# A change to a kernel

A Trainium2 kernel in raw Bass. Each change is traced through the code before it is run; then its result is given, and at the end why.

## The inputs

From the reference program:

~~~python
kernel_name = 'mk_cond_resid_d2_seqx_r8_f7ff6c'
~~~

The reference program's inputs, by name, type and shape:

~~~text
x: float32 [128, 32, 512]
itok_B_78_3631: int32 [128]
itok_B_2_6: int32 [128]
L0_cond_log_dt: float32 [32]
L0_cond_C: float32 [32, 64, 2]
L0_cond_log_A_real: float32 [32, 64]
L0_cond_A_imag: float32 [32, 64]
L0_cond_D: float32 [32]
L1_cond_W_gate: float32 [1376, 512]
L1_cond_W_up: float32 [1376, 512]
L1_cond_W_down: float32 [512, 1376]
L1_cond_A_gate: float32 [1, 16, 16, 512]
L1_cond_B_gate: float32 [1, 16, 1376, 16]
L1_cond_A_up: float32 [1, 16, 16, 512]
L1_cond_B_up: float32 [1, 16, 1376, 16]
L1_cond_A_down: float32 [1, 16, 16, 1376]
L1_cond_B_down: float32 [1, 16, 512, 16]
~~~

## The kernel

This version passes the check below. Parts that the changes do not touch are left out, as marked.

~~~python
from contextlib import ExitStack
import concourse.bass as bass
from concourse import mybir
F32 = mybir.dt.float32
F16 = mybir.dt.float16
I32 = mybir.dt.int32
ALU = mybir.AluOpType
ACT = mybir.ActivationFunctionType
P = 128
NB, NH, NL = 128, 32, 512
NST = 64
FF = 1376
R = 16
NAD = 16
KL = NL // P
FT = (FF + P - 1) // P
FLAST = FF - (FT - 1) * P
FH0 = 6 * P
FH1 = FF - FH0
FHS = [FH0, FH1]
CA, CC = 16, 32
KROW = NL + P
NW = 2 * KL * FF + FT * NL
WD0 = 2 * KL * FF
WCH = WD0 // NH
TB = 8
NT = NB // TB
TOK = TB * NH
Q = TOK // P
assert WD0 % NH == 0 and WCH <= NL
S_X, S_W, S_T, S_ACT, S_T2 = 8.0, 256.0, 4.0, 4.0, 2.0
G_SCALE = S_X * S_W
O_SCALE = S_ACT * S_W
assert S_T * S_W == 0.5 * G_SCALE and S_T2 * S_W == 0.5 * O_SCALE
TWO_PI = 6.283185307179586
PI_HI = 6.28125
PI_LO = TWO_PI - PI_HI
INV_HI = 0.15915493667125702
INV_LO = 1 / TWO_PI - INV_HI
TURN = 6.283185
LN2 = 0.6931471805599453
LN2_HI = 0.693145751953125
LN2_LO = LN2 - LN2_HI
MAGIC = 12582912.0
EXP_C = [1 / 5040, 1 / 720, 1 / 120, 1 / 24, 1 / 6, 0.5, 1.0, 1.0]
NLA = 2 * KL * R * NAD // 4
NLB = FF // 2
OFF_B = 4 * NLA
OFF_AD = OFF_B + 8 * NLB
NLD = 4 * FT * R
OFF_BD = OFF_AD + 4 * NLD
def build(nc, xt, wall, lora, par, dvec, length, adapter, out):
    ctx = ExitStack()
    with ctx:
        def sb(name, shape, dt):
            return ctx.enter_context(nc.sbuf_tensor(name, shape, dt))
        def sem(name):
            return ctx.enter_context(nc.semaphore(name))
        krev = nc.dram_tensor("krev", [NH, KROW], F32, kind="Internal").ap()
        a_scr = nc.dram_tensor("a_scr", [NAD, P, 2, 2 * KL * R], F16, kind="Internal").ap()
        b_scr = nc.dram_tensor("b_scr", [NAD, 3, R, 2, FF], F16, kind="Internal").ap()
        ad_scr = nc.dram_tensor("ad_scr", [NAD, P, 2, FT * R], F16, kind="Internal").ap()
        bd_scr = nc.dram_tensor("bd_scr", [NAD, 2, R, 2, NL], F16, kind="Internal").ap()
        w_hi = sb("w_hi", [P, NW], F16)
        w_lo = sb("w_lo", [P, NW], F16)
        x1 = sb("x1", [P, KL, NH, NB], F32)
        up_lora = sb("up_lora", [P, 4 * 2 * FF], F16)
# ... lines 68 to 74 left out
        wring = sb("wring", [P, 4, NL], F32)
# ... lines 76 to 96 left out
        NE = CA + CC + 1
        NX = NH * NE
        def tmp(i, n0, shape):
            n = 1
            for s in shape:
                n *= s
            v = wf[i][:, n0:n0 + n]
            if len(shape) == 2:
                v = v.rearrange("p (a b) -> p a b", a=shape[0])
            return v
# ... lines 107 to 118 left out
        lags = wf[1][:, at1:at1 + NE]
        ioti = wf[1][:, at1 + 64:at1 + 64 + KL * NB]
        leni = wf[1][:, at1 + 64 + KL * NB:at1 + 64 + KL * NB + NB].bitcast(I32)
        lenf = wf[1][:, at1 + 64 + KL * NB + NB:at1 + 64 + KL * NB + 2 * NB]
        at1 += 64 + KL * NB + 2 * NB
        zrow = wf[1][0:NH, at1:at1 + P]
        onehot = wf[1][0:1, at1 + P:at1 + P + CA]
# ... lines 126 to 128 left out
        def col(n=NH):
            s0[0] += n
            assert small0 + s0[0] <= NW // 2
            return wf[1][:, small0 + s0[0] - n:small0 + s0[0]]
        params = col(5 * NH)
# ... lines 134 to 137 left out
        a_re, d_re, d_im, e_re, e_im, w_re, w_im, den, ct_re, ct_im, u1, u2, coef_p, coef_q = \
            [col() for _ in range(14)]
        ps = ctx.enter_context(nc.psum_tensor("ps", [P, 8, 512], F32))
        s_par = sem("s_par")
        s_x = sem("s_x")
        s_pool = sem("s_pool")
        s_v = sem("s_v")
        s_a = sem("s_a")
        s_k = sem("s_k")
        s_kd = sem("s_kd")
        assert FT % 2 == 1
        HB = 4
        HT = 8
        SPLIT, SPLIT_FIRST = ((1, 3), 5), ((4, 6), 7)
        AD_AT = 6
        SPLIT_AT = {2: (0, 1), 3: (2,), 4: (3, 4), 5: (5,), 6: (6,), 7: (7, 8), 8: (9,), 9: (10,)}
        BD_AT = (2, 6)
        assert NH // HT * 2 == 8
        s_s = [sem(f"s_s{i}") for i in range(HB)]
        s_r = sem("s_r")
        s_w = [sem(f"s_w{i}") for i in range(HB)]
        s_y = sem("s_y")
        s_ym = sem("s_ym")
        s_x1 = sem("s_x1")
        s_wh = sem("s_wh")
        s_wl = sem("s_wl")
        s_ai = [sem(f"s_ai{i}") for i in range(4)]
        s_ah0 = sem("s_ah0")
        s_al0 = sem("s_al0")
        s_as = sem("s_as")
        s_bi = [sem(f"s_bi{i}") for i in range(2)]
# ... lines 169 to 197 left out
        s_al = sem("s_al")
# ... lines 199 to 206 left out
        def wait(eng, s, v):
            if not isinstance(v, int) or v > 0:
                eng.wait_ge(s, v)
        block = ctx.enter_context(nc.Block())
        NPAR = 4
        def parts(flat, n):
            return flat[:, 0:2 * n].bitcast(F32), flat[:, 2 * n:3 * n], flat[:, 3 * n:4 * n]
        def piece_a(i):
            return parts(up_lora[:, 2 * FF * i:2 * FF * (i + 1)], NLA)
        def piece_b(blk):
            return parts(up_lora[:, 2 * FF * blk:2 * FF * (blk + 1)], NLB)
        def piece_ad():
            return parts(ad_buf[:].rearrange("p b e k r -> p (b e k r)"), NLD)
        def piece_bd():
            return parts(down_lora[:, :], NL)
        V_STEP = {}
        V_KSB = [0]
        G_STEP = {"exp": 22, "mag": 23, "fac2": 24}
        def vector_part_a(dve, v):
            n = [0]
            def step(ins, name=None):
                n[0] += 1
                ins.then_inc(s_v, 1)
                dve.wait_ge(s_v, n[0])
                if name:
                    V_STEP[name] = n[0]
            def exp_poly(x, k, r, p, o):
                step(v.tensor_scalar(k, x, 1 / LN2, -125.0, ALU.mult, ALU.max))
                step(v.tensor_scalar(k, k, 126.0, MAGIC, ALU.min, ALU.add))
                step(v.tensor_scalar(k, k, MAGIC, None, ALU.subtract))
                step(v.scalar_tensor_tensor(r, k, -LN2_HI, x, ALU.mult, ALU.add))
                step(v.scalar_tensor_tensor(r, k, -LN2_LO, r, ALU.mult, ALU.add))
                step(v.tensor_scalar(p, r, EXP_C[0], None, ALU.mult))
                for c in EXP_C[1:-1]:
                    step(v.scalar_tensor_tensor(p, p, c, r, ALU.add, ALU.mult))
                step(v.tensor_scalar(o.bitcast(I32), k, 127.0, 8388608.0, ALU.add, ALU.mult))
                step(v.scalar_tensor_tensor(o, p, 1.0, o, ALU.add, ALU.mult))
            def bc(x, m):
                return x.unsqueeze(2).to_broadcast([x.shape[0], NH, m])
# ... lines 246 to 281 left out
            step(v.tensor_tensor(u2, e_re, a_im, ALU.mult))
            step(v.tensor_tensor(u1, u1, u2, ALU.subtract))
            step(v.tensor_tensor(w_im, u1, den, ALU.mult))
            step(v.tensor_tensor(u1, c_re, w_re, ALU.mult))
            step(v.tensor_tensor(u2, c_im, w_im, ALU.mult))
            step(v.tensor_tensor(ct_re, u1, u2, ALU.subtract))
            step(v.tensor_tensor(u1, c_re, w_im, ALU.mult))
            step(v.tensor_tensor(u2, c_im, w_re, ALU.mult))
# ... lines 290 to 298 left out
            step(v.tensor_tensor(g1, g1, mag_t[:, :, FAC1], ALU.mult), "factors")
            step(v.tensor_copy(lenf, leni))
            step(v.tensor_tensor(mask, lenf.unsqueeze(1).to_broadcast([P, KL, NB]),
                                 ioti.rearrange("p (k b) -> p k b", k=KL), ALU.is_gt))
            step(v.memset(pair_sel[:], 0.0))
            for b in range(4):
                step(v.memset(pair_sel[32 * b:32 * b + 32, b % 2:b % 2 + 1], 1.0))
            dve.wait_ge(s_k, 1)
            step(v.tensor_copy(ksb[0:CA, 0:16].rearrange("p h c -> p (h c)"), ps[0:CA, 4, :]))
            V_KSB[0] = n[0]
        @block.vector
        def _(dve):
            v = nc.vector
            vector_part_a(dve, v)
            def head(h, j):
                dve.wait_ge(s_y, h + 1)
                v.tensor_tensor(ym[:, j % 2, :], ps[:, j % 2, :], mask.rearrange("p k b -> p (k b)"),
                                ALU.mult).then_inc(s_ym, 1)
                dve.wait_ge(s_wh, h + 1)
                v.scalar_tensor_tensor(w_lo[:, bass.ds(h * WCH, WCH)], wring[:, j % HB, 0:WCH], S_W,
                                       w_hi[:, bass.ds(h * WCH, WCH)], ALU.mult, ALU.subtract).then_inc(s_wl, 1)
                xs = x1[:, :, bass.ds(h, 1), :].rearrange("p k a b -> p k (a b)")
                dve.wait_ge(s_ym, h + 1)
                v.tensor_tensor(xs, xs, ym[:, j % 2, :].rearrange("p (k b) -> p k b", k=KL),
                                ALU.add).then_inc(s_x1, 1)
            def piece_b_lo(g, blk):
                raw, hi, lo = piece_b(blk)
                dve.wait_ge(s_bh, g * 2 + blk + 1)
                v.scalar_tensor_tensor(lo, raw, S_W, hi, ALU.mult, ALU.subtract).then_inc(s_bl, 1)
            def piece_ad_lo(g):
                raw, hi, lo = piece_ad()
                dve.wait_ge(s_adh, g + 1)
                v.scalar_tensor_tensor(lo, raw, S_W, hi, ALU.mult, ALU.subtract).then_inc(s_adl, 1)
            def heads(g, first):
                b_at, ad_at = SPLIT_FIRST if first else SPLIT
                for j in range(HT):
                    head(g * HT + j, j)
                    if j in b_at:
                        piece_b_lo(g, b_at.index(j))
                    if j == ad_at:
                        piece_ad_lo(g)
# ... lines 340 to 344 left out
            def stage_lo(t, par):
                dve.wait_ge(s_xh, t + 1)
                for k in range(KL):
                    v.scalar_tensor_tensor(xstage[:, par, 1, k].rearrange("p b h -> p h b"),
                                           x1[:, k, :, bass.ds(t * TB, TB)], S_X,
                                           xstage[:, par, 0, k].rearrange("p b h -> p h b"),
                                           ALU.mult, ALU.subtract).then_inc(s_xl, 1)
            def lora_pairs(t):
                dve.wait_ge(s_ta, t + 1)
# ... lines 354 to 363 left out
                v.scalar_tensor_tensor(val[:, :, 1, :], sel[:], 1.0, val[:, :, 0, :], ALU.mult,
                                       ALU.subtract).then_inc(s_val, 1)
                dve.wait_ge(s_val, t * 3 + 3)
                wait(dve, s_tp, t)
# ... lines 368 to 370 left out
            def lora_down(t):
                dve.wait_ge(s_d, (t + 1) * FT)
                wait(dve, s_t2p, t)
                for b in range(4):
                    rows = slice(32 * b, 32 * b + 32)
                    v.tensor_scalar(t2[rows, :, 2 * R * b:2 * R * b + R], ps[rows, 4:6, R * b:R * b + R],
                                    S_T2 / O_SCALE, None, ALU.mult).then_inc(s_t2h, 1)
                dve.wait_ge(s_t2h, (t + 1) * 4)
                for b in range(4):
                    rows = slice(32 * b, 32 * b + 32)
                    v.scalar_tensor_tensor(t2[rows, :, 2 * R * b + R:2 * R * (b + 1)],
                                           ps[rows, 4:6, R * b:R * b + R], S_T2 / O_SCALE,
                                           t2[rows, :, 2 * R * b:2 * R * b + R],
                                           ALU.mult, ALU.subtract).then_inc(s_t2, 1)
            def down_turned(t):
                dve.wait_ge(s_t2p, t + 1)
                wait(dve, s_acc, t)
                v.tensor_copy(t2a[:], ps[:, 6, 0:P].bitcast(F16).rearrange("p (q n) -> p q n", q=Q))\
                    .then_inc(s_t2a, 1)
            def evacuate(t):
                dve.wait_ge(s_acc, t + 1)
                wait(dve, s_out, t * 16)
                v.tensor_scalar(out_sb[:, 1, :], ps[:, 3, :], 1 / O_SCALE, None, ALU.mult).then_inc(s_ev1, 1)
            def block_act(t, par, m):
                n = t * FT + m
                turn = (par + m) % 2
                rows = slice(0, min(P, FF - m * P))
                dve.wait_ge(s_sg, n + 1)
                v.scalar_tensor_tensor(af[rows, turn], ps[rows, turn, TOK:2 * TOK], S_ACT / G_SCALE,
                                       sg[rows, turn], ALU.mult, ALU.mult).then_inc(s_af, 1)
                dve.wait_ge(s_ah, n + 1)
                v.tensor_tensor(act_hl[rows, m, 1], af[rows, turn], act_hl[rows, m, 0],
                                ALU.subtract).then_inc(s_al, 1)
            def piece_bd_lo(i):
                raw, hi, lo = piece_bd()
                dve.wait_ge(s_bdh, i + 1)
                v.scalar_tensor_tensor(lo, raw, S_W, hi, ALU.mult, ALU.subtract).then_inc(s_bdl, 1)
            def down_lo(m):
                dve.wait_ge(s_wh, NH + m + 1)
                v.scalar_tensor_tensor(w_lo[:, WD0 + m * NL:WD0 + (m + 1) * NL], wring[:, m % HB, :], S_W,
                                       w_hi[:, WD0 + m * NL:WD0 + (m + 1) * NL], ALU.mult,
                                       ALU.subtract).then_inc(s_wl, 1)
            def tile(t, par, first, last):
                for m in range(FT):
                    block_act(t, par, m)
                    if first and m in BD_AT:
                        piece_bd_lo(BD_AT.index(m))
                    for d in SPLIT_AT.get(m, ()) if first else ():
                        down_lo(d)
                    if m == 0 and not first:
                        lora_down(t - 1)
                    if m == 1 and not first:
                        down_turned(t - 1)
                    if m == 2 and not first:
                        evacuate(t - 1)
                    if m == 3 and not last:
                        stage_lo(t + 1, 1 - par)
                    if m == 6 and not last:
                        lora_pairs(t + 1)
            stage_lo(0, 0)
            lora_pairs(0)
            tile(0, 0, True, False)
            with dve.Fori(0, (NT - 2) // 2) as g:
                tile(g * 2 + 1, 1, False, False)
# ... lines 435 to 438 left out
            evacuate(NT - 1)
        @block.scalar
        def _(act):
            s = nc.scalar
            def piece_a_hi(i):
                raw, hi, _ = piece_a(i)
                act.wait_ge(s_ai[i], 16)
                s.activation(hi, raw, ACT.Copy, scale=S_W).then_inc(s_ah0, 1)
                act.wait_ge(s_ah0, 2 * i + 1)
                s.activation(raw, raw, ACT.Copy, scale=S_W).then_inc(s_ah0, 1)
            def piece_b_hi(g, blk, first):
                raw, hi, _ = piece_b(blk)
                act.wait_ge(s_bi[blk], 16 * (g + 1))
                if not first:
                    act.wait_ge(s_bs[blk], 16 * 3 * g)
                s.activation(hi, raw, ACT.Copy, scale=S_W).then_inc(s_bh, 1)
            def piece_ad_hi(g, first):
                raw, hi, _ = piece_ad()
                act.wait_ge(s_adi, 16 * (g + 1))
                if not first:
                    act.wait_ge(s_ads, 16 * 2 * g)
                s.activation(hi, raw, ACT.Copy, scale=S_W).then_inc(s_adh, 1)
            top, low = slice(0, NST), slice(NST, 2 * NST)
            act.wait_ge(s_pool, 14)
            act.wait_ge(s_v, V_STEP["theta"])
            s.activation(sin_t[:, :, 0:CA + 1], theta[:, :, 0:CA + 1], ACT.Sin, scale=-TURN).then_inc(s_a, 1)
            act.wait_ge(s_v, V_STEP["abs_1"])
            s.activation(cos_t[:, :, 0:CA + 1], abs_t[:, :, 0:CA + 1], ACT.Sin, bias=half_pi[:, 0:1],
                         scale=-TURN).then_inc(s_a, 1)
            s.activation(sin_t[low, :, FAC2], theta[low, :, FAC2], ACT.Sin, scale=-TURN).then_inc(s_a, 1)
            act.wait_ge(s_v, V_STEP["abs_2"])
            s.activation(sin_t[top, :, FAC2], abs_t[top, :, FAC2], ACT.Sin, bias=half_pi[top, 0:1],
                         scale=-TURN).then_inc(s_a, 1)
            act.wait_ge(s_g, G_STEP["mag"])
            s.activation(mag_t, mag_t, ACT.Exp).then_inc(s_a, 1)
            for i in range(4):
                piece_a_hi(i)
            def head(g, j, first):
                h = g * HT + j
                act.wait_ge(s_s[j % HB], 16 * (2 * g + j // HB + 1))
                if not first:
                    act.wait_ge(s_y, h - 1)
                s.activation(toep[:, j % 2, :], s_ring[:, j % HB, ::-1], ACT.Copy).then_inc(s_r, 1)
                act.wait_ge(s_w[j % HB], 16 * (2 * g + j // HB + 1))
                s.activation(w_hi[:, bass.ds(h * WCH, WCH)], wring[:, j % HB, 0:WCH], ACT.Copy, scale=S_W)\
                    .then_inc(s_wh, 1)
            def heads(g, first):
                b_at, ad_at = SPLIT_FIRST if first else SPLIT
                for j in range(HT):
                    head(g, j, first and j < 2)
                    if j in b_at:
                        piece_b_hi(g, b_at.index(j), first)
                    if j == ad_at:
                        piece_ad_hi(g, first)
            act.wait_ge(s_k, 1)
            s.activation(ksb[0:CA, 16:32].rearrange("p h c -> p (h c)"), ps[0:CA, 5, :], ACT.Copy).then_inc(s_a, 1)
            act.wait_ge(s_kd, 32)
            heads(0, True)
            with act.Fori(1, NH // HT) as g:
                heads(g, False)
            def stage_hi_first():
                for h0, h1 in ((0, NH - HT), (NH - HT, NH)):
                    act.wait_ge(s_x1, h1)
                    last = s.activation(xstage[:, 0, 0, :, :, h0:h1].rearrange("p k b h -> p k h b"),
                                        x1[:, :, h0:h1, 0:TB], ACT.Copy, scale=S_X)
                last.then_inc(s_xh, 1)
            def stage_hi(t, par):
                wait(act, s_acc, t - 1)
                s.activation(xstage[:, par, 0].rearrange("p k b h -> p k h b"),
                             x1[:, :, :, bass.ds(t * TB, TB)], ACT.Copy, scale=S_X).then_inc(s_xh, 1)
            def pairs_turned(t, par):
                act.wait_ge(s_tp, t + 1)
                wait(act, s_gu, (t - 1) * FT)
                s.activation(t_mov[0:3 * 2 * R, par].rearrange("p g q n -> p (g q n)"),
                             ps[0:3 * 2 * R, 6, 0:2 * P].bitcast(F16), ACT.Copy).then_inc(s_tm, 1)
            def evacuate(t):
                act.wait_ge(s_acc, t + 1)
                wait(act, s_out, t * 16)
                s.activation(out_sb[:, 0, :], ps[:, 2, :], ACT.Copy, scale=1 / O_SCALE).then_inc(s_ev0, 1)
            def block_act(t, par, m):
                n = t * FT + m
                turn = (par + m) % 2
                rows = slice(0, min(P, FF - m * P))
                act.wait_ge(s_gu, n + 1)
                wait(act, s_af, n - 1)
                s.activation(sg[rows, turn], ps[rows, turn, 0:TOK], ACT.Silu, scale=1 / G_SCALE).then_inc(s_sg, 1)
                act.wait_ge(s_af, n + 1)
                wait(act, s_d, n + 1 - FT)
                s.activation(act_hl[rows, m, 0], af[rows, turn], ACT.Copy).then_inc(s_ah, 1)
            def piece_bd_hi(i):
                raw, hi, _ = piece_bd()
                act.wait_ge(s_bdi, 16 * (i + 1))
                wait(act, s_bds, 16 * 4 * i)
                s.activation(hi, raw, ACT.Copy, scale=S_W).then_inc(s_bdh, 1)
            def down_hi(m):
                act.wait_ge(s_w[m % HB], 16 * (NH // HB + m // HB + 1))
                s.activation(w_hi[:, WD0 + m * NL:WD0 + (m + 1) * NL], wring[:, m % HB, :], ACT.Copy,
                             scale=S_W).then_inc(s_wh, 1)
            def tile(t, par, first, last):
                for m in range(FT):
                    block_act(t, par, m)
                    if first and m in BD_AT:
                        piece_bd_hi(BD_AT.index(m))
                    for d in SPLIT_AT.get(m, ()) if first else ():
                        down_hi(d)
                    if m == 2 and not first:
                        evacuate(t - 1)
                    if m == 3 and not last:
                        stage_hi(t + 1, 1 - par)
                    if m == 8 and not last:
                        pairs_turned(t + 1, 1 - par)
            stage_hi_first()
            pairs_turned(0, 0)
            tile(0, 0, True, False)
            with act.Fori(0, (NT - 2) // 2) as g:
                tile(g * 2 + 1, 1, False, False)
                tile(g * 2 + 2, 0, False, False)
            tile(NT - 1, 1, False, True)
            evacuate(NT - 1)
        @block.tensor
        def _(pe):
            mm = nc.tensor.matmul
            pe.wait_ge(s_v, V_STEP["factors"])
            pe.wait_ge(s_g, G_STEP["fac2"])
            for h in range(NH):
                c0 = CC * (h % 16)
                mm(ps[0:CA, 4 + h // 16, c0:c0 + CC], g1[:, h, :], fac2[:, h, :],
                   start=(h % 16 == 0), stop=False, skip_group_check=True)
            for i in range(2):
# ... lines 568 to 570 left out
            def head(h, j, first):
                pe.wait_ge(s_r, h + 1)
                if not first:
                    pe.wait_ge(s_ym, h - 1)
                for lk in range(KL):
                    for mk in range(lk + 1):
                        last = mm(ps[:, j % 2, lk * P:(lk + 1) * P], toep[:, j % 2, (lk - mk) * P:(lk - mk + 1) * P],
                                  x1[:, mk, bass.ds(h, 1), :].rearrange("p a b -> p (a b)"),
                                  start=(mk == 0), stop=(mk == lk))
                last.then_inc(s_y, 1)
            pe.wait_ge(s_x, 16 * (NH // HB))
            for j in range(HB):
                head(j, j, j < 2)
            with pe.Fori(1, NH // HB) as g:
                for j in range(HB):
                    head(g * HB + j, j, False)
            def lora_a(t, par):
                if not (isinstance(t, int) and t == 0):
                    pe.wait_ge(s_xl, (t + 1) * KL)
                pe.wait_ge(s_ga, 16 * TB * (t + 1))
                wait(pe, s_tt, t * 2)
                if isinstance(t, int) and t == 0:
                    pe.wait_ge(s_wl, NH)
                for q in range(Q):
                    for k in range(KL):
                        if isinstance(t, int) and t == 0:
                            pe.wait_ge(s_xl, k + 1)
                        for xe, ae in ((0, 0), (0, 1), (1, 0)):
                            last = mm(ps[:, 7, q * P:(q + 1) * P],
                                      xstage[:, par, xe, k, 4 * q:4 * q + 4, :].rearrange("p b h -> p (b h)"),
                                      a_buf[:, 4 * q:4 * q + 4, ae, k, :],
                                      start=(k == 0 and xe == 0 and ae == 0), stop=(k == KL - 1 and xe == 1))
                last.then_inc(s_ta, 1)
            def turn_pairs(t):
                pe.wait_ge(s_tt, (t + 1) * 2)
                wait(pe, s_t2a, t - 1)
                for g in range(2):
                    for q in range(Q):
                        last = nc.tensor.transpose(ps[0:3 * 2 * R, 6, (g * Q + q) * 64:(g * Q + q) * 64 + 64].bitcast(F16),
                                                   tt[:, q * 2 + g].rearrange("p j n -> p (j n)"), ident[:])
                last.then_inc(s_tp, 1)
            def gate_up(t, par, m, between=None):
                n = t * FT + m
                turn = (par + m) % 2
                f = min(P, FF - m * P)
                wait(pe, s_af, n - 1)
                half = 1 if m * P >= FH0 else 0
                fo = m * P - half * FH0
                for g in range(2):
                    o = ps[0:f, turn, g * TOK:(g + 1) * TOK]
                    for k in range(KL):
                        c0 = (g * KL + k) * FF + m * P
                        for we, xe in ((0, 0), (0, 1), (1, 0)):
                            w = (w_hi, w_lo)[we]
                            mm(o, w[:, c0:c0 + f], xstage[:, par, xe, k].rearrange("p b h -> p (b h)"),
                               start=(k == 0 and we == 0 and xe == 0), stop=False)
                    if m == 0 and g == 0:
                        if between is not None:
                            between()
                        pe.wait_ge(s_tm, t + 1)
                    if g == 0 and m * P in (0, FH0):
                        pe.wait_ge(s_gb[half], 16 * TB * (t + 1))
                    for j in range(4):
                        last = mm(ps[0:f, turn, g * TOK + 64 * j:g * TOK + 64 * j + 64],
                                  b_half[half][0:3 * 2 * R, j, g, fo:fo + f],
                                  t_mov[0:3 * 2 * R, par, g, j // 2, 64 * (j % 2):64 * (j % 2) + 64],
                                  start=False, stop=(j == 3))
                last.then_inc(s_gu, 1)
            def down(t, m):
                kf = min(P, FF - m * P)
                pe.wait_ge(s_al, t * FT + m + 1)
                if isinstance(t, int) and t == 0:
                    pe.wait_ge(s_wl, NH + m + 1)
                if m == 0:
                    pe.wait_ge(s_gad, 16 * TB * (t + 1))
                    wait(pe, s_ev0, t)
                    wait(pe, s_ev1, t)
                    wait(pe, s_t2, t * 4)
                for q in range(Q):
                    w = slice(WD0 + m * NL, WD0 + (m + 1) * NL)
                    for ae, we in ((0, 0), (0, 1), (1, 0)):
                        a = act_hl[0:kf, m, ae, q * P:(q + 1) * P]
                        first = m == 0 and ae == 0 and we == 0
                        mm(ps[:, 2 + q, :], a, (w_hi, w_lo)[we][0:kf, w], start=first, stop=False)
                        last = mm(ps[:, 4 + q, 0:4 * R], a, ad_buf[0:kf, 4 * q:4 * q + 4, we, m, :],
                                  start=first, stop=(m == FT - 1 and ae == 1))
                last.then_inc(s_d, 1)
            def turn_down(t):
                pe.wait_ge(s_t2, (t + 1) * 4)
                wait(pe, s_tm, t + 1)
                for q in range(Q):
                    last = nc.tensor.transpose(ps[:, 6, q * 64:q * 64 + 64].bitcast(F16), t2[:, q, :], ident[:])
                last.then_inc(s_t2p, 1)
            def finish(t, par):
                pe.wait_ge(s_t2a, t + 1)
                pe.wait_ge(s_gbd, 16 * TB * (t + 1))
                for q in range(Q):
                    for e in range(2):
                        mm(ps[:, 2 + q, :], t2a[:, q, :], bd_buf[:, q, e, :], start=False, stop=False)
                    for k in range(KL):
                        for e in range(2):
                            last = mm(ps[:, 2 + q, k * P:(k + 1) * P], xstage[:, par, e, k, 4 * q:4 * q + 4, :].rearrange("p b h -> p (b h)"),
                                      ident_x[:], start=False, stop=(k == KL - 1 and e == 1))
                last.then_inc(s_acc, 1)
            def tile(t, par, first, last):
                for m in range(FT):
                    gate_up(t, par, m, (lambda: turn_pairs(0)) if first and m == 0 else None)
                    if not first:
                        if m == 0:
                            down(t - 1, FT - 1)
                        if m == 1:
                            turn_down(t - 1)
                        if m == 2:
                            finish(t - 1, 1 - par)
                    if m == 6 and not last:
                        lora_a(t + 1, 1 - par)
                    if m == 8 and not last:
                        turn_pairs(t + 1)
                    for d in (DOWN_AT_0 if first else DOWN_AT).get(m, ()):
                        down(t, d)
            DOWN_AT_0 = {8: (0, 1, 2, 3, 4), 9: (5, 6, 7), 10: (8, 9)}
            DOWN_AT = {4: (0, 1, 2), 5: (3, 4), 6: (5,), 7: (6,), 8: (7,), 9: (8,), 10: (9,)}
            lora_a(0, 0)
            tile(0, 0, True, False)
            with pe.Fori(0, (NT - 2) // 2) as g:
                tile(g * 2 + 1, 1, False, False)
                tile(g * 2 + 2, 0, False, False)
            tile(NT - 1, 1, False, True)
            down(NT - 1, FT - 1)
            turn_down(NT - 1)
            finish(NT - 1, 1)
        @block.sync
        def _(sp):
            sp.dma_start(params, par).then_inc(s_par, 16)
            sp.dma_start(dval, dvec.unsqueeze(0)).then_inc(s_par, 16)
            sp.dma_start(leni, length.partition_broadcast(P)).then_inc(s_par, 16)
            sp.dma_start(adapter_sb[:], adapter).then_inc(s_par, 16)
            for i in range(4):
                sp.dma_start(piece_a(i)[0], lora[:, NLA * i:NLA * (i + 1)]).then_inc(s_ai[i], 16)
            for q in range(NH // HB):
                sp.dma_start(x1[:, :, q * HB:(q + 1) * HB, :],
                             xt[:, q].rearrange("p k (h b) -> p k h b", h=HB)).then_inc(s_x, 16)
            def indices(t):
                return [sp.value_load(adapter_sb[:, bass.ds(t * TB + j, 1)], min_val=0, max_val=NAD - 1)
                        for j in range(TB)]
            def fetch_a(t, idx):
                wait(sp, s_ta, t)
                for j, a in enumerate(idx):
                    sp.dma_start(a_buf[:, j].rearrange("p e k n -> p e (k n)"),
                                 a_scr[bass.ds(a, 1)].squeeze(0)).then_inc(s_ga, 16)
            def strip_load(h, slot, first):
                if not first:
                    sp.wait_ge(s_r, h - HB + 1)
                sp.dma_start(s_ring[:, slot, :], strip(h)).then_inc(s_s[slot], 16)
            def weight_load(h, slot, first):
                if not first:
                    sp.wait_ge(s_wl, h - HB + 1)
                sp.dma_start(wring[:, slot, 0:WCH], wall[:, bass.ds(h * WCH, WCH)]).then_inc(s_w[slot], 16)
            def strip(h):
                return bass.AP(krev.tensor, h * KROW, [[1, P], [1, NL]])
            def load_b(g, blk, first):
                src = lora[:, bass.ds(g * NLB + OFF_B + 4 * NLB * blk, NLB)]
                if not first:
                    sp.wait_ge(s_bl, g * 2 + blk - 1)
                sp.dma_start(piece_b(blk)[0], src).then_inc(s_bi[blk], 16)
            def store_b(g, blk):
                _, hi, lo = piece_b(blk)
                col = g * NLB
                sp.wait_ge(s_bl, g * 2 + blk + 1)
                for e, src in ((2, lo), (1, hi), (0, hi)):
                    dst = bass.AP(b_scr.tensor, col + (24 * blk + e) * R * 2 * FF,
                                  [[3 * R * 2 * FF, 8], [2 * FF, R], [1, NLB]])
                    sp.dma_start(dst, src).then_inc(s_bs[blk], 16)
            def load_ad(g, first):
                src = lora[:, bass.ds(g * NLD + OFF_AD, NLD)]
                if not first:
                    sp.wait_ge(s_adl, g)
                sp.dma_start(piece_ad()[0], src).then_inc(s_adi, 16)
            def store_ad(g):
                _, hi, lo = piece_ad()
                row = g * (4 * P * 2 * FT * R)
                sp.wait_ge(s_adl, g + 1)
                for e, src in ((1, lo), (0, hi)):
                    dst = bass.AP(ad_scr.tensor, row + e * FT * R, [[2 * FT * R, P], [P * 2 * FT * R, 4], [1, FT * R]])
                    sp.dma_start(dst, src.rearrange("p (a n) -> p a n", a=4)).then_inc(s_ads, 16)
            def store_a():
                for i in range(4):
                    sp.wait_ge(s_al0, i + 1)
                    for e, src in enumerate(piece_a(i)[1:]):
                        sp.dma_start(a_scr[4 * i:4 * i + 4, :, e, :].rearrange("a p n -> p a n"),
                                     src.rearrange("p (a n) -> p a n", a=4)).then_inc(s_as, 16)
# ... lines 762 to 780 left out
            sp.wait_ge(s_pool, 1)
            sp.dma_start(krev[:, NL:KROW], zrow).then_inc(s_kd, 16)
            sp.wait_ge(s_par, 16 * NPAR)
            adapters = indices(0)
            sp.wait_ge(s_v, V_KSB[0])
            sp.wait_ge(s_a, 6)
            sp.dma_start(krev[:, 0:NL].rearrange("h (a c) -> a h c", a=CA), ksb[0:CA]).then_inc(s_kd, 16)
            sp.wait_ge(s_kd, 32)
            heads(0, True)
# ... lines 790 to 796 left out
            def fetch_b(t, idx, half, prev):
                if prev:
                    sp.wait_ge(s_gu, (t - 1) * FT + (FH0 // P if half == 0 else FT))
                f0 = FH0 * half
                for j, a in enumerate(idx):
                    r0 = 3 * R * (j % 2)
                    sp.dma_start(b_half[half][r0:r0 + 3 * R, j // 2],
                                 b_scr[bass.ds(a, 1), :, :, :, f0:f0 + FHS[half]]
                                 .rearrange("a e r g f -> (a e r) g f")).then_inc(s_gb[half], 16)
            def fetch_ad(t, idx, prev):
                if prev:
                    sp.wait_ge(s_d, t * FT)
                else:
                    sp.wait_ge(s_ads, 16 * 2 * 4)
                for j, a in enumerate(idx):
                    sp.dma_start(ad_buf[:, j].rearrange("p e k n -> p e (k n)"),
                                 ad_scr[bass.ds(a, 1)].squeeze(0)).then_inc(s_gad, 16)
            def fetch_bd(t, idx, prev):
                if prev:
                    sp.wait_ge(s_acc, t)
                else:
                    sp.wait_ge(s_bds, 16 * 4 * 2)
                for j, a in enumerate(idx):
                    r0 = 2 * R * (j % 4)
                    sp.dma_start(bd_buf[r0:r0 + 2 * R, j // 4],
                                 bd_scr[bass.ds(a, 1)].rearrange("a e r g f -> (a e r) g f")).then_inc(s_gbd, 16)
            def load_down(m):
                sp.wait_ge(s_wl, NH + m + 1 - HB)
                sp.dma_start(wring[:, m % HB, :], wall[:, WD0 + m * NL:WD0 + (m + 1) * NL])\
                    .then_inc(s_w[m % HB], 16)
            def store(t):
                sp.wait_ge(s_ev0, t + 1)
                sp.wait_ge(s_ev1, t + 1)
                sp.dma_start(out[bass.ds(t * TOK, TOK), :].rearrange("(q p) n -> p q n", q=Q), out_sb[:])\
                    .then_inc(s_out, 16)
            fetch_b(0, adapters, 0, False)
            store_ad(NH // HT - 1)
            for m in range(HB):
                load_down(m)
            fetch_b(0, adapters, 1, False)
            second = indices(1)
            fetch_a(1, second)
            for m in range(HB, 7):
                load_down(m)
            fetch_ad(0, adapters, False)
            for m in range(7, FT):
                load_down(m)
            fetch_b(1, second, 0, True)
            fetch_bd(0, adapters, False)
            fetch_b(1, second, 1, True)
            fetch_ad(1, second, True)
            fetch_bd(1, second, True)
            with sp.Fori(2, NT) as t:
                idx = indices(t)
                store(t - 2)
                fetch_a(t, idx)
                fetch_b(t, idx, 0, True)
                fetch_b(t, idx, 1, True)
                fetch_ad(t, idx, True)
                fetch_bd(t, idx, True)
            store(NT - 2)
            store(NT - 1)
            sp.wait_ge(s_out, 16 * NT)
        @block.gpsimd
        def _(pool):
            g = nc.gpsimd
# ... lines 863 to 867 left out
            g.memset(lags[:, STEP:STEP + 1], 1.0).then_inc(s_pool, 1)
            g.iota(ioti.rearrange("p (k b) -> p k b", k=KL), [[P, KL], [0, NB]], base=0, channel_multiplier=1,
                   allow_small_or_imprecise_dtypes=True).then_inc(s_pool, 1)
            g.memset(onehot, 0.0).then_inc(s_pool, 1)
# ... lines 872 to 882 left out
            def step(ins):
                steps[0] += 1
                ins.then_inc(s_g, 1)
                pool.wait_ge(s_g, steps[0])
# ... lines 887 to 898 left out
            step(g.tensor_tensor(eg_o, eg_p, eg_o, ALU.mult))
            assert steps[0] == G_STEP["exp"], steps
            step(g.tensor_tensor(mag_t, d_re.unsqueeze(2).to_broadcast([P, NH, NE]),
                                 lags.unsqueeze(1).to_broadcast([P, NH, NE]), ALU.mult))
            pool.wait_ge(s_a, 5)
            step(g.tensor_tensor(fac2, mag_t[:, :, FAC2], sin_t[:, :, FAC2], ALU.mult))
            for i in range(4):
                raw, hi, lo = piece_a(i)
                pool.wait_ge(s_ah0, 2 * (i + 1))
                g.tensor_tensor(lo, raw, hi, ALU.subtract).then_inc(s_al0, 1)
            pool.wait_ge(s_y, NH)
            for i in range(2):
                wait(pool, s_bds, 16 * 4 * i)
                pool.dma_start(piece_bd()[0], lora[:, OFF_BD + i * NL:OFF_BD + (i + 1) * NL]).then_inc(s_bdi, 16)
                pool.wait_ge(s_bdl, i + 1)
                _, hi, lo = piece_bd()
                for d in range(2):
                    for e, src in enumerate((hi, lo)):
                        pool.dma_start(bd_scr[8 * i:8 * i + 8, d, :, e, :], src).then_inc(s_bds, 16)
def kernel(x, itok_B_78_3631, itok_B_2_6, L0_cond_log_dt, L0_cond_C, L0_cond_log_A_real, L0_cond_A_imag, L0_cond_D,
           L1_cond_W_gate, L1_cond_W_up, L1_cond_W_down, L1_cond_A_gate, L1_cond_B_gate, L1_cond_A_up,
           L1_cond_B_up, L1_cond_A_down, L1_cond_B_down):
    import numpy as np
    import concourse.bacc as bacc
    from concourse.bass_utils import run_bass_kernel_spmd
    def arr(a):
        return np.asarray(a)
    xt = arr(x).transpose(2, 1, 0).reshape(KL, P, NH // 4, 4 * NB).transpose(1, 2, 0, 3)
    wall = np.zeros((P, NW), np.float32)
    for g, w in enumerate((L1_cond_W_gate, L1_cond_W_up)):
        wall[:, g * KL * FF:(g + 1) * KL * FF] = arr(w).T.reshape(KL, P, FF).transpose(1, 0, 2).reshape(P, KL * FF)
    wd = np.zeros((FT * P, NL), np.float32)
    wd[:FF] = arr(L1_cond_W_down).T
    wall[:, WD0:] = wd.reshape(FT, P, NL).transpose(1, 0, 2).reshape(P, FT * NL)
    a_gu = np.stack([arr(L1_cond_A_gate)[0], arr(L1_cond_A_up)[0]])
    a_gu = a_gu.reshape(2, NAD, R, KL, P).transpose(4, 1, 3, 0, 2).reshape(P, 4, NLA)
    parts = [a_gu[:, i] for i in range(4)]
    b_t = [arr(b)[0].transpose(0, 2, 1).reshape(NAD * R, FF) for b in (L1_cond_B_gate, L1_cond_B_up)]
    parts += [b_t[gu][blk * P:(blk + 1) * P] for blk in range(2) for gu in range(2)]
    ad = np.zeros((NAD, R, FT * P), np.float32)
    ad[:, :, :FF] = arr(L1_cond_A_down)[0]
    ad = ad.reshape(NAD, R, FT, P).transpose(3, 0, 2, 1).reshape(P, 4, 4 * FT * R)
    bd = arr(L1_cond_B_down)[0].transpose(0, 2, 1).reshape(2, P, NL)
    parts += [ad[:, i] for i in range(4)] + [bd[0], bd[1]]
    c = arr(L0_cond_C)
    par = [np.broadcast_to(arr(L0_cond_log_dt), (NST, NH)), arr(L0_cond_log_A_real).T, arr(L0_cond_A_imag).T,
           c[:, :, 0].T, c[:, :, 1].T]
    par = np.tile(np.concatenate(par, axis=1), (2, 1))
    ins = {
        "xt": xt, "wall": wall, "lora": np.concatenate(parts, axis=1),
        "par": par, "dvec": arr(L0_cond_D),
        "length": arr(itok_B_78_3631), "adapter": arr(itok_B_2_6).reshape(1, NB),
    }
    nc = bacc.Bacc("TRN2", target_bir_lowering=False, num_devices=1)
    arrays, aps = {}, {}
    for name, a in ins.items():
        a = np.ascontiguousarray(a)
        arrays[name] = a
        aps[name] = nc.dram_tensor(name, a.shape, mybir.dt.from_np(a.dtype), kind="ExternalInput").ap()
    y = nc.dram_tensor("y", (NB * NH, NL), F32, kind="ExternalOutput").ap()
    build(nc, out=y, **aps)
    r = run_bass_kernel_spmd(nc, [arrays], core_ids=[0])
    return r.results[0]["y"].reshape(NB, NH, NL)
~~~

## The check

Each version is built for the chip and then run in the instruction-level simulator with its race detector on. The run must end, and the outputs must be finite and agree with the reference within bounds. A version can fail by a data race, a semaphore race, a deadlock, NaN or inf, wrong values, a read of memory that it has not written, or a refusal by the build. The simulator fills memory that was never written with NaN and refuses most reads of bytes that still belong to an earlier tile.

## Change 1, to the kernel above

~~~diff
--- before.py
+++ after.py
@@ -22,12 +22,17 @@
 KROW = NL + P
 NW = 2 * KL * FF + FT * NL
 WD0 = 2 * KL * FF
-WCH = WD0 // NH
+WM = 2 * KL * P
+EARLY = 8
+WCH = EARLY * WM // NH
+LATE = [(c, min(NL, WD0 - c)) for c in range(EARLY * WM, WD0, NL)]
+N_GU = len(LATE)
+LATE += [(WD0 + m * NL, NL) for m in range(FT)]
 TB = 8
 NT = NB // TB
 TOK = TB * NH
 Q = TOK // P
-assert WD0 % NH == 0 and WCH <= NL
+assert EARLY * WM % NH == 0 and WCH <= NL
 S_X, S_W, S_T, S_ACT, S_T2 = 8.0, 256.0, 4.0, 4.0, 2.0
 G_SCALE = S_X * S_W
 O_SCALE = S_ACT * S_W
@@ -150,7 +155,9 @@
         HT = 8
         SPLIT, SPLIT_FIRST = ((1, 3), 5), ((4, 6), 7)
         AD_AT = 6
-        SPLIT_AT = {2: (0, 1), 3: (2,), 4: (3, 4), 5: (5,), 6: (6,), 7: (7, 8), 8: (9,), 9: (10,)}
+        SPLIT_AT = {1: (0,), 2: (1, 2), 3: (3,), 4: (4, 5), 5: (6, 7), 6: (8,), 7: (9, 10), 8: (11, 12), 9: (13, 14),
+                    10: (15, 16)}
+        assert sorted(i for c in SPLIT_AT.values() for i in c) == list(range(len(LATE)))
         BD_AT = (2, 6)
         assert NH // HT * 2 == 8
         s_s = [sem(f"s_s{i}") for i in range(HB)]
@@ -311,12 +318,12 @@
             v = nc.vector
             vector_part_a(dve, v)
             def head(h, j):
+                dve.wait_ge(s_wh, h + 1)
+                v.scalar_tensor_tensor(w_lo[:, bass.ds(h * WCH, WCH)], wring[:, j % HB, 0:WCH], S_W,
+                                       w_hi[:, bass.ds(h * WCH, WCH)], ALU.mult, ALU.subtract).then_inc(s_wl, 1)
                 dve.wait_ge(s_y, h + 1)
                 v.tensor_tensor(ym[:, j % 2, :], ps[:, j % 2, :], mask.rearrange("p k b -> p (k b)"),
                                 ALU.mult).then_inc(s_ym, 1)
-                dve.wait_ge(s_wh, h + 1)
-                v.scalar_tensor_tensor(w_lo[:, bass.ds(h * WCH, WCH)], wring[:, j % HB, 0:WCH], S_W,
-                                       w_hi[:, bass.ds(h * WCH, WCH)], ALU.mult, ALU.subtract).then_inc(s_wl, 1)
                 xs = x1[:, :, bass.ds(h, 1), :].rearrange("p k a b -> p k (a b)")
                 dve.wait_ge(s_ym, h + 1)
                 v.tensor_tensor(xs, xs, ym[:, j % 2, :].rearrange("p (k b) -> p k b", k=KL),
@@ -405,10 +412,10 @@
                 raw, hi, lo = piece_bd()
                 dve.wait_ge(s_bdh, i + 1)
                 v.scalar_tensor_tensor(lo, raw, S_W, hi, ALU.mult, ALU.subtract).then_inc(s_bdl, 1)
-            def down_lo(m):
-                dve.wait_ge(s_wh, NH + m + 1)
-                v.scalar_tensor_tensor(w_lo[:, WD0 + m * NL:WD0 + (m + 1) * NL], wring[:, m % HB, :], S_W,
-                                       w_hi[:, WD0 + m * NL:WD0 + (m + 1) * NL], ALU.mult,
+            def late_lo(i):
+                c0, n = LATE[i]
+                dve.wait_ge(s_wh, NH + i + 1)
+                v.scalar_tensor_tensor(w_lo[:, c0:c0 + n], wring[:, i % HB, 0:n], S_W, w_hi[:, c0:c0 + n], ALU.mult,
                                        ALU.subtract).then_inc(s_wl, 1)
             def tile(t, par, first, last):
                 for m in range(FT):
@@ -416,7 +423,7 @@
                     if first and m in BD_AT:
                         piece_bd_lo(BD_AT.index(m))
                     for d in SPLIT_AT.get(m, ()) if first else ():
-                        down_lo(d)
+                        late_lo(d)
                     if m == 0 and not first:
                         lora_down(t - 1)
                     if m == 1 and not first:
@@ -530,17 +537,17 @@
                 act.wait_ge(s_bdi, 16 * (i + 1))
                 wait(act, s_bds, 16 * 4 * i)
                 s.activation(hi, raw, ACT.Copy, scale=S_W).then_inc(s_bdh, 1)
-            def down_hi(m):
-                act.wait_ge(s_w[m % HB], 16 * (NH // HB + m // HB + 1))
-                s.activation(w_hi[:, WD0 + m * NL:WD0 + (m + 1) * NL], wring[:, m % HB, :], ACT.Copy,
-                             scale=S_W).then_inc(s_wh, 1)
+            def late_hi(i):
+                c0, n = LATE[i]
+                act.wait_ge(s_w[i % HB], 16 * (NH // HB + i // HB + 1))
+                s.activation(w_hi[:, c0:c0 + n], wring[:, i % HB, 0:n], ACT.Copy, scale=S_W).then_inc(s_wh, 1)
             def tile(t, par, first, last):
                 for m in range(FT):
                     block_act(t, par, m)
                     if first and m in BD_AT:
                         piece_bd_hi(BD_AT.index(m))
                     for d in SPLIT_AT.get(m, ()) if first else ():
-                        down_hi(d)
+                        late_hi(d)
                     if m == 2 and not first:
                         evacuate(t - 1)
                     if m == 3 and not last:
@@ -614,12 +621,14 @@
                 turn = (par + m) % 2
                 f = min(P, FF - m * P)
                 wait(pe, s_af, n - 1)
+                if isinstance(t, int) and t == 0 and m >= EARLY:
+                    pe.wait_ge(s_wl, NH + sum(c < (m + 1) * WM for c, _ in LATE[:N_GU]))
                 half = 1 if m * P >= FH0 else 0
                 fo = m * P - half * FH0
                 for g in range(2):
                     o = ps[0:f, turn, g * TOK:(g + 1) * TOK]
                     for k in range(KL):
-                        c0 = (g * KL + k) * FF + m * P
+                        c0 = m * WM + (g * KL + k) * f
                         for we, xe in ((0, 0), (0, 1), (1, 0)):
                             w = (w_hi, w_lo)[we]
                             mm(o, w[:, c0:c0 + f], xstage[:, par, xe, k].rearrange("p b h -> p (b h)"),
@@ -640,7 +649,7 @@
                 kf = min(P, FF - m * P)
                 pe.wait_ge(s_al, t * FT + m + 1)
                 if isinstance(t, int) and t == 0:
-                    pe.wait_ge(s_wl, NH + m + 1)
+                    pe.wait_ge(s_wl, NH + N_GU + m + 1)
                 if m == 0:
                     pe.wait_ge(s_gad, 16 * TB * (t + 1))
                     wait(pe, s_ev0, t)
@@ -688,10 +697,11 @@
                         turn_pairs(t + 1)
                     for d in (DOWN_AT_0 if first else DOWN_AT).get(m, ()):
                         down(t, d)
-            DOWN_AT_0 = {8: (0, 1, 2, 3, 4), 9: (5, 6, 7), 10: (8, 9)}
+            DOWN_AT_0 = {9: (0, 1, 2, 3), 10: (4, 5, 6, 7, 8, 9)}
             DOWN_AT = {4: (0, 1, 2), 5: (3, 4), 6: (5,), 7: (6,), 8: (7,), 9: (8,), 10: (9,)}
             lora_a(0, 0)
             tile(0, 0, True, False)
+            pe.wait_ge(s_wl, NH + len(LATE))
             with pe.Fori(0, (NT - 2) // 2) as g:
                 tile(g * 2 + 1, 1, False, False)
                 tile(g * 2 + 2, 0, False, False)
@@ -820,10 +830,10 @@
                     r0 = 2 * R * (j % 4)
                     sp.dma_start(bd_buf[r0:r0 + 2 * R, j // 4],
                                  bd_scr[bass.ds(a, 1)].rearrange("a e r g f -> (a e r) g f")).then_inc(s_gbd, 16)
-            def load_down(m):
-                sp.wait_ge(s_wl, NH + m + 1 - HB)
-                sp.dma_start(wring[:, m % HB, :], wall[:, WD0 + m * NL:WD0 + (m + 1) * NL])\
-                    .then_inc(s_w[m % HB], 16)
+            def load_late(i):
+                c0, n = LATE[i]
+                sp.wait_ge(s_wl, NH + i + 1 - HB)
+                sp.dma_start(wring[:, i % HB, 0:n], wall[:, c0:c0 + n]).then_inc(s_w[i % HB], 16)
             def store(t):
                 sp.wait_ge(s_ev0, t + 1)
                 sp.wait_ge(s_ev1, t + 1)
@@ -831,16 +841,16 @@
                     .then_inc(s_out, 16)
             fetch_b(0, adapters, 0, False)
             store_ad(NH // HT - 1)
-            for m in range(HB):
-                load_down(m)
+            for i in range(HB):
+                load_late(i)
             fetch_b(0, adapters, 1, False)
             second = indices(1)
             fetch_a(1, second)
-            for m in range(HB, 7):
-                load_down(m)
+            for i in range(HB, 11):
+                load_late(i)
             fetch_ad(0, adapters, False)
-            for m in range(7, FT):
-                load_down(m)
+            for i in range(11, len(LATE)):
+                load_late(i)
             fetch_b(1, second, 0, True)
             fetch_bd(0, adapters, False)
             fetch_b(1, second, 1, True)
@@ -925,8 +935,10 @@
         return np.asarray(a)
     xt = arr(x).transpose(2, 1, 0).reshape(KL, P, NH // 4, 4 * NB).transpose(1, 2, 0, 3)
     wall = np.zeros((P, NW), np.float32)
-    for g, w in enumerate((L1_cond_W_gate, L1_cond_W_up)):
-        wall[:, g * KL * FF:(g + 1) * KL * FF] = arr(w).T.reshape(KL, P, FF).transpose(1, 0, 2).reshape(P, KL * FF)
+    gu = np.stack([arr(w).T.reshape(KL, P, FF).transpose(1, 0, 2) for w in (L1_cond_W_gate, L1_cond_W_up)], axis=1)
+    for m in range(FT):
+        block = gu[..., m * P:(m + 1) * P].reshape(P, -1)
+        wall[:, m * WM:m * WM + block.shape[1]] = block
     wd = np.zeros((FT * P, NL), np.float32)
     wd[:FF] = arr(L1_cond_W_down).T
     wall[:, WD0:] = wd.reshape(FT, P, NL).transpose(1, 0, 2).reshape(P, FT * NL)
~~~

### Trace

1. The diff, hunk by hunk.
 - Constants: `WM`, `EARLY`, `WCH`, `LATE` and `N_GU` re-cut the columns of `wall`, `w_hi` and `w_lo`.
 - `SPLIT_AT`: slots of the late pieces in tile 0.
 - DVE `head`: the `w_lo` write moves ahead of the `ym` product (`s_wh`, `s_wl`, `s_y`, `s_ym`, PSUM banks 0 and 1).
 - `late_lo`, `late_hi` and `load_late` replace the `down_*` forms (`wring`, `s_w`, `s_wh`, `s_wl`).
 - PE `gate_up`: a new `s_wl` wait and a new `c0`. `down`: the wait is offset by `N_GU`. `DOWN_AT_0` moves, and a wait is added before the Fori.
 - SP: ranges 0..3, 4..10 and 11..16.
 - Host: the layout of `wall`.

2. Constants. WM = 1024, WCH = 8192/32 = 256, WD0 = 11008. The range from 8192 by 512 gives 8192, 8704, 9216, 9728, 10240, 10752, the last with n = 256. So N_GU = 6 and len(LATE) = 17. `SPLIT_AT` lists 0, 1-2, 3, 4-5, 6-7, 8, 9-10, 11-12, 13-14, 15-16, which is 17 indices in order. Both asserts hold, and coverage is exact: heads 0..8191, late pieces 8192..11007, down pieces 11008..16639.

3. Does the host layout match `c0 = m * WM + (g * KL + k) * f`? `gu` has shape [P, 2, KL, FF]. The block for m flattens with element (g, k, j) at (g*4+k)*f + j. For m = 10, f = 96 and the block is 768 wide, from 10240 to 11008. At g = 1, k = 3 the read is 10912..11007. The two agree, including the ragged block, and no read crosses into the down weights.

4. Does each gate/up read follow its write? For m < 8 the highest column is 8191, written by head 31. `lora_a(0)` holds PE at `pe.wait_ge(s_wl, NH)` before tile 0. For m = 8 the count of c < 9216 is 2, so the wait is 34 and pieces 0 and 1 reach 9215. For m = 9 the wait is 36, covering through 10239. For m = 10 it is 38, covering through 11007. `s_wl` is raised only by DVE, whose queue the Trainium skill's PSUM page describes as strict FIFO, and each increment is attached to the engine instruction.

5. Do the down reads follow theirs? `down(0, m)` reads piece 6+m, whose increment makes s_wl = 32+6+m+1, exactly the new wait. `down(0, 10)` runs inside the Fori with t not an int, so that branch emits nothing. `pe.wait_ge(s_wl, NH + len(LATE))` waits for 49, which is piece 16. That line covers it and every later tile.

6. Ring slots. The heads load each of four slots 8 times, so late piece i is load 8 + i//4 + 1 on slot i % 4: `16 * (NH // HB + i // HB + 1)`. Piece 0 waits 144, piece 5 waits 160 on slot 1, piece 16 waits 208 on slot 0. `load_late(i)` waits s_wl ≥ 32+i-3, the subtraction of piece i-4 (or head 28+i, same slot). That subtraction waited on `s_wh`, so the ACT read is finished too. At i = 16 the wait is 45, piece 12. Only one DMA per slot semaphore is in flight. Piece 5 loads, converts and subtracts 0:256 throughout, so the stale upper half is never read.

7. Can tile 0 deadlock on SP? SP order is loads 0-3, fetch_b half 1, fetch_a(1), loads 4-10, fetch_ad(0), loads 11-16.
 - Load 3 needs s_wl 32, met by the heads. `fetch_a(1)` needs s_ta 1, from `lora_a(0)`.
 - Load 10 needs 39, piece 6 at DVE m = 5. Load 16 needs piece 12 at DVE m = 8.
 - PE's `lora_a(1)` after m = 6 needs fetch_a(1), which sits behind load 3 only. The first `down` needs fetch_ad(0), behind load 10, and PE reaches it after gate_up 9. Of PE's work, DVE at m = 5 needs only gate_up 5.
 - ACT at m = 1 needs load 0, at m = 4 loads 4 and 5. At m = 5 it needs load 7, which waits for 36, piece 3 from m = 3. At m = 10 it needs load 16, released at m = 8.
 Each edge points backwards.

8. Can PE block DVE? After gate_up(9) come downs 0-3, needing up to 42, piece 9 at DVE m = 7, and s_al 4. After gate_up(10) come downs 4-9, needing 48, piece 15 at DVE m = 10, which follows block_act 10. That needs s_gu 11, already attached to an issued matmul. ACT's `wait(act, s_d, n + 1 - FT)` is at most 0 in tile 0. The wait for 49 needs piece 16, also in m = 10. `lora_pairs(1)` at DVE m = 6 needs s_ta 2, issued after gate_up 6. `pairs_turned(1)` needs turn_pairs(1) after gate_up 8, now with no down behind it. No cycle appears.

9. DVE head order. For head h DVE first waits s_wh ≥ h+1. ACT reaches that after its toep copy with s_y ≥ h-1, so PE head h-2 must be done, which waits s_ym ≥ h-3. DVE has by then finished ym h-1. So head h proceeds. New demand: ym(h) now needs weight load h. The SP `heads` is left out. From the printed waits, a strip ahead of weight h that waits on toep of head ≤ h needs at most PE head h-2, hence ym h-4. A later toep already needed w_hi(h) on the in-order ACT queue. No new cycle is found.

10. Did anything rely on s_wl ≥ 32 implying ym(31)? Formerly it did: PE overwrites banks 0 and 1 in gate_up(0,0) and (0,1), and DVE reads them in ym 30 and 31. A bank conflict is the concern. `lora_a(0)` also has `pe.wait_ge(s_xl, k + 1)`, and `stage_lo(0, 0)` follows every head on DVE. So s_xl ≥ 1 comes after ym 31, and gate_up is behind it. The order stands through a different semaphore.

11. Scratch in `wf` appears to lie over the weight buffers (`assert small0 + s0[0] <= NW // 2`), and its exact layout is left out. Could the reorder overwrite something alive, read by every ym? Before ym(31) the old code had already written w_lo up to 31*344 = 10664. The new code has written 8192. Since whatever ym reads survived the larger range, it survives this one. For heads 0-2 the new reach before ym is 256, 512, 768 against 0, 344, 688, still inside what later ym reads had to tolerate. `zrow` is read by a DMA whose s_kd 32 ACT awaits before head 0's w_hi. The scratch-reading matmuls precede s_k. Other columns are overwritten later than before, none earlier in tile 0.

12. RAW on DVE itself: the add still sits behind `dve.wait_ge(s_ym, h + 1)`. `late_lo` reads w_hi behind its s_wh wait. Operands keep their dtypes, memories and widths ≤ 512. Moving downs from m = 8 to 9 touches banks 2-5, started by down(0,0) with `start=first`. Neither lora_a (bank 7) nor turn_pairs (bank 6) shares them.

13. Weighing. Counts, slots, layout and both new PE waits close. The riskiest new access is PE's write of banks 0 and 1 after the heads, now no longer guarded by s_wl; `pe.wait_ge(s_xl, k + 1)` closes it. What remains is the unseen SP `heads` and the scratch map, where the printed lines show nothing against the change. The forecast is a pass.

Verdict before the run: it passes the check (chance of passing: 90 in 100).

### Result

The version passed the check.

## Why change 1 passed

A near version failed with a data race:

~~~text
RaceCondition: Single-core race (core 0)
READ(w_hi) without proper synchronization with prior op WRITE(w_hi) which is Activation instruction #136, but this READ is only synchronized with Activation instructions through #135.
Prior Instruction I-1252 : ACT Activation wait:S[s_w0]>=208 out=[dt.float16@w_hi_set+16128:[[16640, 128], [1, 512]]] in=[dt.float32@wring_set:[[2048, 128], [1, 512]], 0, 256, 0] func=ActivationFunctionType.Copy  update:S[s_wh]++1
[cut]
~~~

From that version to this one:

~~~diff
--- before.py
+++ after.py
@@ -702,4 +702,5 @@
             lora_a(0, 0)
             tile(0, 0, True, False)
+            pe.wait_ge(s_wl, NH + len(LATE))
             with pe.Fori(0, (NT - 2) // 2) as g:
                 tile(g * 2 + 1, 1, False, False)
~~~

The weakest place is the last down product of tile 0. `down(t - 1, FT - 1)` runs inside the `Fori`, where `t` is no Python int, so its `s_wl` wait is not emitted and `s_al` ≥ 11 is all that covers the weights.

In the kernel before the change this sufficed: `SPLIT_AT` had `9: (10,)`, so DVE finished the last piece before `block_act` 10 raised `s_al`, and that piece's subtraction had waited on `s_wh`.

The change puts pieces 15 and 16 at m = 10, after `block_act`, so `s_al` says nothing of piece 16. The added `pe.wait_ge(s_wl, NH + len(LATE))` waits for 49, which is piece 16 subtracted and, through `late_lo`'s `s_wh` wait, converted.

The near version lacks only that line. Its message names the ACT write at `w_hi_set+16128` = 11008 + 10·512 with `S[s_w0]>=208`, which is piece 16. "Only synchronized … through #135" fits `down(0, 9)`'s wait for 48, piece 15; that the unordered READ is the matmul of `down(0, 10)` is likely, as the message cut does not name it.

The deciding rule comes from the code: a wait built only for an integer `t` is not emitted in the loop, so a read first made there must be covered some other way. The message confirms it. The near version on a chip: not run.

The trace in hindsight. Step 5 decided it: "That branch emits nothing", and the wait for 49 is piece 16. The near message confirms both.

Step 13 ranked the bank 0 and 1 rewrite as riskiest; step 10's `s_xl` chain does close it, but the near failure lies at step 5's place. Step 5 did not note that `s_al` had covered piece 10 before.

Steps 9 and 11 rested on the left-out SP `heads` and scratch layout; the pass settles in the simulator that neither deadlock nor scratch overwrite occurred.

To carry over. When late producer steps move behind the increment that the consumer waits on, check the consumer's first trip inside the loop, where waits guarded by `isinstance(t, int)` are not emitted.
